# A change to a kernel

A Trainium2 kernel in raw Bass. Each change is traced through the code before it is run; then its result is given, and at the end why.

## The inputs

From the reference program:

~~~python
kernel_name = 'mk_decoder_postln_d1_seqx_r8_24f122'
~~~

The reference program's inputs, by name, type and shape:

~~~text
x: float32 [16, 128, 256]
ctx_512: float32 [16, 128, 64]
L0_attn_Wqkv_w: float32 [288, 256]
L0_attn_Wqkv_b: float32 [288]
L0_attn_out_w: float32 [256, 256]
L0_attn_out_b: float32 [256]
L0_ffn_gate_w: float32 [256, 8]
L0_ffn_base_gate_up: float32 [256, 1024]
L0_ffn_base_down: float32 [512, 256]
L0_ffn_expert_gate_up: float32 [8, 256, 1024]
L0_ffn_expert_down: float32 [8, 512, 256]
~~~

## The kernel

This version passes the check below. Parts that the changes do not touch are left out, as marked.

~~~python
from contextlib import ExitStack
import numpy as np
import concourse.bass as bass
from concourse import mybir
F32 = mybir.dt.float32
F32R = mybir.dt.float32r
BF16 = mybir.dt.bfloat16
ALU = mybir.AluOpType
ACT = mybir.ActivationFunctionType
AX = mybir.AxisListType
B, S, D = 16, 128, 256
HEADS, HD = 16, 16
XKV, XG, XD = 8, 4, 8
INNER, EXPERTS = 512, 8
P = 128
# ... lines 16 to 18 left out
SCALE_S = float(HD) ** -0.5
SCALE_X = float(XD) ** -0.5
# ... lines 21 to 24 left out
SLOTS = SORTED + SORTED % 2
# ... lines 26 to 31 left out
HALF = 2 * INNER + INNER // P // 2 * D
AHEAD = 3
HT_RING = 5
PIECE = 512
PIECES = HALF // PIECE
# ... lines 37 to 62 stand in the diff
    ("s_split", 0, 4), ("c_keys", 0, 1), ("x_bias", 0, 2), ("base_split", 0, 2),
]
SP_ORDER = [
    ("load_xT", 0, 4), ("load_ctx", 0, 2), ("load_base", 0, 2), ("load_x", 0, 2),
    ("store_w", 0, 0), ("load_w", 0, 3), ("store_x2", 0, -2),
]
DELTAS = [d for order in (PE_ORDER, ACT_ORDER, DVE_ORDER, POOL_ORDER, SP_ORDER) for _, _, d in order]
FIRST_STEP, LAST_STEP = -max(DELTAS), B - 1 - min(DELTAS)
UNROLL = 4
# ... lines 72 to 89 stand in the diff
class Seq:
    def __init__(self, off, i=None, stride=2):
        self.off, self.i, self.stride = off, i, stride
    def at(self, per, plus=0):
        v = per * self.off + plus
        return v if self.i is None else self.i * (self.stride * per) + v
    def back(self, n):
        return Seq(self.off - n, self.i, self.stride)
    @property
    def odd(self):
# ... lines 100 to 103 left out
def wait(eng, sem, seq, per=1, upto=None):
    assert seq.i is None or seq.exists
    if seq.exists:
        eng.wait_ge(sem, seq.at(per, per if upto is None else upto))
class Ring:
# ... lines 109 to 113 left out
    def slot(self, stage, unit, seq, part=0):
        n = self._at(stage, unit, part)
        return ((seq.off - self.uses[n][3]) * len(self.uses) + n) % self.slots
    def wait_free(self, eng, sems, stage, unit, seq, part=0):
        n = self._at(stage, unit, part)
        at = (seq.off - self.uses[n][3]) * len(self.uses) + n
        while True:
            at -= self.slots
            step, m = divmod(at, len(self.uses))
            _, _, _, delta, name, per, upto = self.uses[m]
            if step + delta < -2 * len(self.uses):
                return
            before = Seq(step + delta, seq.i, seq.stride)
            assert seq.i is None or before.exists
            if before.exists:
                eng.wait_ge(sems[name], before.at(per, upto))
                return
def rings():
    score, prob, summed, misc = [], [], [], []
# ... lines 133 to 146 stand in the diff
def decoder_layer(nc, x, xT, ctx, ctxT, wqkvT, bqkv, woT, bo, gate_w, base_gu, base_down, expert_w, consts, routing, out):
    x2 = nc.dram_tensor("x2", (B * S, D), F32, kind="Internal").ap()
    shared = nc.dram_tensor("chosen_y", (CHOICES * B * S, D), F32, kind="Internal").ap()
    split = nc.dram_tensor("split_w", (EXPERTS, 4 * PIECES, P, PIECE), F32, kind="Internal").ap()
    with ExitStack() as both:
        def sb(name, shape, dt=F32, scope=both):
            return scope.enter_context(nc.sbuf_tensor(name, shape, dt))
# ... lines 154 to 157 left out
        ident = sb("ident", [P, P])
# ... lines 159 to 170 left out
def attention(nc, x, xT, ctx, ctxT, wqkvT, bqkv, woT, bo, consts, stream, ident, eps, base_gu, base_down,
              gate_w, gate, base_hi, base_lo, base_dn, base_loaded, base_split, expert_w, split, split_stored, xT2, x2, x2_stored,
              logits):
    score_ring, prob_ring, sum_ring, misc_ring = rings()
    with ExitStack() as scope:
        def sb(name, shape, dt=F32):
            return scope.enter_context(nc.sbuf_tensor(name, shape, dt))
        def two(name, shape, dt=F32):
            return [sb(f"{name}{p}", shape, dt) for p in range(2)]
        scores = scope.enter_context(nc.psum_tensor("scores", [P, 2, 1024], F32))
        sums = scope.enter_context(nc.psum_tensor("sums", [P, 2, 512], F32))
        misc = scope.enter_context(nc.psum_tensor("misc", [P, 2, 512], F32))
# ... lines 183 to 191 left out
        xT_in, x_in = two("xT_in", [P, 2, S]), two("x_in", [P, D])
        ctxT_in, ctx_in = two("ctxT_in", [96, 2, S]), two("ctx_in", [P, XKV * XD])
        xT_hi, xT_lo = two("xT_hi", [P, 2, S], F32R), two("xT_lo", [P, 2, S], F32R)
        x_bias = two("x_bias", [P, D])
        qkv = sb("qkv", [P, QKV])
# ... lines 197 to 206 stand in the diff
        rows_c = sb("rows_c", [P, 8, 96], F32R)
# ... lines 208 to 217 stand in the diff
        norm = {k: dict(stats=sb(f"stats_{k}", [P, 6]), mv=sb(f"mv_{k}", [P, 2]), ln=sb(f"ln_{k}", [P, 1]),
                        r=sb(f"r_{k}", [P, 1]), t=sb(f"t_{k}", [P, 3])) for k in "sc"}
        raw_base = sb("raw_base", [P, 2, 2 * INNER])
        raw_w, halves = two("raw_w", [P, HALF]), two("halves", [P, 2, HALF], F32R)
        names = """w_high w_low x2_turned x2_read x2_logit x2_logit_read base_high consts_loaded weights_loaded w_hi w_split wo_split tables values_set
            xT_hi_set xT_split x_biased s_qkv_full s_qkv_read s_rows_hi s_rows_lo s_q_full s_q_read s_k_full s_k_read
            s_max_full s_max_read s_shift_full s_shift_read s_main_full s_exp s_summed s_sum_read
            s_out_full s_den_set s_ctx s_ctx_full s_ctx_hi s_ctx_read s_res_full s_res_read s_stats s_mv s_ln s_rsqrt0
            s_newton x1_set
            ctx_k_hi ctx_k_lo ctx_k_set ctx_v_set c_rows_hi c_rows_lo c_q_full c_q_read c_max_full c_max_read c_shift_full
            c_shift_read c_main_full c_exp c_summed c_sum_read c_out_full c_den_set c_ctx c_res
            c_stats c_mv c_ln c_rsqrt0 c_newton x2_set""".split()
        sem = {n: scope.enter_context(nc.semaphore(n)) for n in names}
        xT_loaded = [scope.enter_context(nc.semaphore(f"xT_loaded{p}")) for p in range(2)]
        x_loaded = [scope.enter_context(nc.semaphore(f"x_loaded{p}")) for p in range(2)]
        ctx_loaded = [scope.enter_context(nc.semaphore(f"ctx_loaded{p}")) for p in range(2)]
        w_loaded = [scope.enter_context(nc.semaphore(f"w_loaded{p}")) for p in range(2)]
# ... lines 235 to 240 stand in the diff
                    seq = Seq(s + delta, i, UNROLL)
                    if seq.exists:
                        stages[stage](seq, unit)
            for s in range(FIRST_STEP, LAST_STEP + 1):
                step(s)
        def wait_loaded(eng, sems, seq, loads=1):
            v = 16 * loads * (seq.off // 2 + 1)
            eng.wait_ge(sems[seq.odd], v if seq.i is None else seq.i * (8 * loads * seq.stride) + v)
        block = scope.enter_context(nc.Block())
        @block.sync
        def _(sp):
# ... lines 252 to 257 left out
            def load_xT(seq, unit):
                tokens = bass.ds(seq.at(S), S)
                wait(sp, sem["xT_split"], seq.back(2))
                sp.dma_start(xT_in[seq.odd][:], xT.rearrange("(k p) t -> p k t", p=P)[:, :, tokens])\
                    .then_inc(xT_loaded[seq.odd], 16)
                if seq.i is None and seq.off == 0:
                    load_wo()
            def load_x(seq, unit):
                tokens = bass.ds(seq.at(S), S)
                wait(sp, sem["x_biased"], seq.back(2))
                sp.dma_start(x_in[seq.odd][:], x[tokens, :]).then_inc(x_loaded[seq.odd], 16)
            def load_ctx(seq, unit):
                tokens = bass.ds(seq.at(S), S)
                wait(sp, sem["ctx_k_lo"], seq.back(2))
                wait(sp, sem["ctx_v_set"], seq.back(2))
                sp.dma_start(ctxT_in[seq.odd][:], ctxT[:, :, tokens]).then_inc(ctx_loaded[seq.odd], 16)
                sp.dma_start(ctx_in[seq.odd][:], ctx[tokens, :]).then_inc(ctx_loaded[seq.odd], 16)
# ... lines 275 to 279 left out
            def load_w(seq, unit):
                wait(sp, sem["w_low"], seq.back(2), 3)
                sp.dma_start(raw_w[seq.odd][:], expert_w[seq.off]).then_inc(w_loaded[seq.odd], 16)
            def store_w(seq, unit):
                wait(sp, sem["w_low"], seq, 3)
                for part in range(2):
                    at = PIECES * (2 * part + seq.odd)
                    sp.dma_start(split[seq.off // 2, at:at + PIECES].rearrange("c p n -> p c n"),
                                 f32(halves[seq.odd][:, part, :]).rearrange("p (c n) -> p c n", n=PIECE)).then_inc(split_stored[seq.odd], 16)
# ... lines 289 to 296 left out
        def _(pool):
            for p in range(2):
                pool.memset(v_s[p][:], 0.0)
                zero = pool.memset(v_c[p][:], 0.0)
            zero.then_inc(sem["values_set"], 1)
# ... lines 302 to 308 stand in the diff
                wait(pool, sem["xT_hi_set"], seq)
                pool.tensor_tensor(xT_lo[p][:], xT_in[p][:], f32(xT_hi[p][:]), ALU.subtract).then_inc(sem["xT_split"], 1)
                if seq.i is None and seq.off == 0:
                    pool.wait_ge(sem["w_hi"], 2)
# ... lines 313 to 321 left out
            def bias(seq, unit):
                p = seq.odd
# ... lines 324 to 326 left out
                wait(pool, sem["s_res_read"], seq.back(2))
                pool.tensor_tensor(x_bias[p][:], x_in[p][:], b_o[:], ALU.add).then_inc(sem["x_biased"], 1)
            def c_keys(seq, unit):
                p = seq.odd
                wait(pool, sem["ctx_k_lo"], seq)
                wait(pool, sem["c_main_full"], seq.back(2), 4)
                for a in range(2):
                    ins = pool.tensor_tensor(
                        k_c[p][0:96, a], f32(k_split[:, a, :]).unsqueeze(1).broadcast_to([96, 4, S]),
                        blk_c[0:96].unsqueeze(2).broadcast_to([96, 4, S]), ALU.mult)
                ins.then_inc(sem["ctx_k_set"], 1)
            run(pool, POOL_ORDER, dict(s_split=s_split, x_bias=bias, c_keys=c_keys, base_split=split_base))
        @block.scalar
        def _(act):
            def c_keys(seq, unit):
                p = seq.odd
                wait_loaded(act, ctx_loaded, seq, 2)
                wait(act, sem["ctx_k_set"], seq.back(1))
                act.copy(k_split[:], ctxT_in[p][:]).then_inc(sem["ctx_k_hi"], 1)
# ... lines 346 to 353 stand in the diff
                wait_loaded(act, xT_loaded, seq)
                wait(act, sem["s_qkv_full"], seq.back(2))
                act.copy(xT_hi[p][:], xT_in[p][:]).then_inc(sem["xT_hi_set"], 1)
                if seq.i is None and seq.off == 0:
                    act.wait_ge(wo_loaded, 32)
                    act.copy(wo_hi[:], raw_wo[:]).then_inc(sem["w_hi"], 1)
            def s_rows(seq, unit):
# ... lines 361 to 367 stand in the diff
                act.copy(rows_s[:, 8, 0:64].rearrange("p (r d) -> p r d", d=HD), qkv[:, D:D + HD].unsqueeze(1).broadcast_to([P, 4, HD]))
                act.copy(v_s[p][:, 0:HD], qkv[:, D + HD:QKV]).then_inc(sem["s_rows_hi"], 1)
            def s_turn(seq, unit):
                wait(act, sem["s_main_full"], seq.back(2), 2)
                for u in range(2):
                    n = misc_ring.slot("s_turn", 0, seq, u)
                    wait(act, sem["s_q_full"], seq, 2, u + 1)
                    act.copy(q_s[seq.odd][0:96, 4 * u:4 * u + 4, :], misc[0:96, n, :].rearrange("p (n t) -> p n t", n=4))\
                        .then_inc(sem["s_q_read"], 1)
            def exp_unit(stage, scores_stage, unit, seq, per, scale, full, exped):
                n, m = score_ring.slot(scores_stage, unit, seq), prob_ring.slot(stage, unit, seq)
                wait(act, sem[full], seq, per, unit + 1)
                prob_ring.wait_free(act, sem, stage, unit, seq)
                act.activation(prob[:, m, :], scores[:, n, :], ACT.Exp, scale=scale).then_inc(sem[exped], 1)
            def s_exp(seq, unit):
                exp_unit("s_exp", "s_main", unit, seq, 2, SCALE_S, "s_main_full", "s_exp")
# ... lines 384 to 398 stand in the diff
                wait(act, sem["s_res_full"], seq.back(1))
                act.copy(ctxT_hi[:], misc[:, n, 0:2 * S].rearrange("p (k t) -> p k t", k=2)).then_inc(sem["s_ctx_hi"], 1)
            def log(k, seq):
                wait(act, sem[f"{k}_mv"], seq)
                wait(act, sem[f"{k}_rsqrt0"], seq.back(1))
                act.activation(norm[k]["ln"][:], norm[k]["mv"][:, 1:2], ACT.Ln, bias=eps[:]).then_inc(sem[f"{k}_ln"], 1)
            def rsqrt(k, seq):
                wait(act, sem[f"{k}_ln"], seq)
                wait(act, sem[f"{k}_newton"], seq.back(1), 3)
                act.activation(norm[k]["r"][:], norm[k]["ln"][:], ACT.Exp, scale=-0.5).then_inc(sem[f"{k}_rsqrt0"], 1)
            def s_log(seq, unit):
                log("s", seq)
            def s_rsqrt(seq, unit):
# ... lines 412 to 414 left out
            def c_rsqrt(seq, unit):
                rsqrt("c", seq)
            def c_rows(seq, unit):
                wait(act, sem["x1_set"], seq)
                wait(act, sem["c_q_full"], seq.back(1), 2)
                for part in (0, 2):
                    for a in range(2):
                        ins = act.copy(
                            rows_c[:, 4 * a:4 * a + 4, 32 * part:32 * part + 32].rearrange("p g (j d) -> p g j d", j=4),
                            x1[seq.off % UNROLL][:, P * a:P * a + P].rearrange("p (j g d) -> p g j d", j=4, g=4))
                ins.then_inc(sem["c_rows_hi"], 1)
            def c_turn(seq, unit):
                wait(act, sem["c_main_full"], seq.back(2), 4)
# ... lines 428 to 432 left out
            def w_high(seq, unit):
                p, n = seq.odd, HALF // 2
                wait_loaded(act, w_loaded, seq)
                if unit == 0 and seq.off >= 2:
                    wait_loaded(act, split_stored, seq.back(2), 2)
                act.copy(halves[p][:, 0, n * unit:n * unit + n], raw_w[p][:, n * unit:n * unit + n]).then_inc(sem["w_high"], 1)
            def x2_logit(seq, unit):
                n = misc_ring.slot("x2_logit", 0, seq)
                wait(act, sem["x2_logit"], seq)
                act.copy(logits[:, seq.off, :], misc[:, n, 0:EXPERTS]).then_inc(sem["x2_logit_read"], 1)
# ... lines 443 to 449 left out
            act.copy(wqkv_hi[:], raw_wqkv[:]).then_inc(sem["w_hi"], 1)
            act.wait_ge(sem["tables"], 1)
            act.wait_ge(sem["values_set"], 2)
            run(act, ACT_ORDER, dict(s_split=s_split, s_rows=s_rows, s_turn=s_turn, s_exp=s_exp, s_read=s_read,
                                     s_proj=s_proj, s_log=s_log, s_rsqrt=s_rsqrt, c_keys=c_keys, c_values=c_values, c_rows=c_rows,
                                     c_turn=c_turn, c_exp=c_exp, c_read=c_read, c_log=c_log, c_rsqrt=c_rsqrt, x2_read=x2_read, w_high=w_high, x2_logit=x2_logit))
        @block.vector
        def _(dve):
# ... lines 458 to 467 left out
            for p in range(2):
                dve.tensor_copy(k_s[p][96:128], blk_s[96:128].unsqueeze(2).broadcast_to([32, 2, S]))
                for a in range(2):
                    ins = dve.tensor_copy(k_c[p][96:128, a], blk_c[96:128].unsqueeze(2).broadcast_to([32, 4, S]))
            ins.then_inc(sem["tables"], 1)
            def s_bias(seq, unit):
                n = misc_ring.slot("s_qkv", 0, seq)
                wait(dve, sem["s_qkv_full"], seq)
                wait(dve, sem["s_rows_lo"], seq.back(1))
                dve.tensor_tensor(qkv[:], misc[:, n, 0:QKV], b_qkv[:], ALU.add).then_inc(sem["s_qkv_read"], 1)
            def s_rows(seq, unit):
# ... lines 479 to 485 left out
            def s_turn(seq, unit):
                n = misc_ring.slot("s_turn", 0, seq, 2)
                wait(dve, sem["s_k_full"], seq)
                wait(dve, sem["s_main_full"], seq.back(2), 2)
                dve.tensor_tensor(k_s[seq.odd][0:96], misc[0:96, n, 0:S].unsqueeze(1).broadcast_to([96, 2, S]),
                                  blk_s[0:96].unsqueeze(2).broadcast_to([96, 2, S]), ALU.mult).then_inc(sem["s_k_read"], 1)
            def row_max(stage, unit, seq, per, full, read, out_, shifted):
                n = score_ring.slot(stage, unit, seq)
                wait(dve, sem[full], seq, per, unit + 1)
                if unit == 0:
                    wait(dve, sem[shifted], seq.back(1))
                dve.tensor_reduce(out_[:, 8 * unit:8 * unit + 8], scores[:, n, :].rearrange("p (h k) -> p h k", k=S),
                                  AX.X, ALU.max).then_inc(sem[read], 1)
            def s_max(seq, unit):
                row_max("s_max", unit, seq, 2, "s_max_full", "s_max_read", max_s, "s_shift_full")
            def c_max(seq, unit):
                row_max("c_max", unit, seq, 4, "c_max_full", "c_max_read", max_c, "c_shift_full")
            def shift_rows(stage, seq, q, neg, full, read):
                n = misc_ring.slot(stage, 0, seq)
                wait(dve, sem[full], seq)
                dve.tensor_tensor(q[seq.odd][96:128], misc[0:32, n, 0:S].unsqueeze(1).broadcast_to([32, 8, S]),
                                  neg.unsqueeze(2).broadcast_to([32, 8, S]), ALU.mult).then_inc(sem[read], 1)
            def s_shift(seq, unit):
# ... lines 509 to 529 stand in the diff
                dve.tensor_tensor(ctxT_lo[:], misc[:, n, 0:2 * S].rearrange("p (k t) -> p k t", k=2), f32(ctxT_hi[:]),
                                  ALU.subtract).then_inc(sem["s_ctx_read"], 1)
            def s_res(seq, unit):
                n = misc_ring.slot("s_res", 0, seq)
                wait(dve, sem["s_res_full"], seq)
                wait(dve, sem["x_biased"], seq)
                wait(dve, sem["x1_set"], seq.back(2))
                dve.tensor_tensor(pre1[seq.odd][:], misc[:, n, 0:D], x_bias[seq.odd][:], ALU.add).then_inc(sem["s_res_read"], 1)
            def s_stats(seq, unit):
                wait(dve, sem["s_res_read"], seq)
                stats("s", seq, pre1[seq.odd])
            def c_stats(seq, unit):
                wait(dve, sem["c_res"], seq)
                stats("c", seq, pre2[seq.odd])
            def stats(k, seq, pre):
                wait(dve, sem[f"{k}_mv"], seq.back(1))
# ... lines 546 to 550 left out
            def mean_var(k, seq):
                wait(dve, sem[f"{k}_newton"], seq.back(1), 3)
                wait(dve, sem[f"{k}_ln"], seq.back(1))
                wait(dve, sem["x1_set" if k == "s" else "x2_set"], seq.back(1))
# ... lines 555 to 557 left out
            def newton(k, seq, unit):
                r, t, mv, done = norm[k]["r"], norm[k]["t"], norm[k]["mv"], sem[f"{k}_newton"]
                if unit == 0:
                    wait(dve, sem[f"{k}_rsqrt0"], seq)
                    wait(dve, sem["x1_set" if k == "s" else "x2_set"], seq.back(1))
                    dve.tensor_scalar(t[:, 0:1], mv[:, 1:2], EPS, r[:], ALU.add, ALU.mult).then_inc(done, 1)
                elif unit == 1:
                    wait(dve, done, seq, 3, 1)
                    dve.tensor_scalar(t[:, 1:2], t[:, 0:1], r[:], -0.5, ALU.mult, ALU.mult).then_inc(done, 1)
                else:
                    wait(dve, done, seq, 3, 2)
                    dve.scalar_tensor_tensor(t[:, 2:3], t[:, 1:2], 1.5, r[:], ALU.add, ALU.mult).then_inc(done, 1)
# ... lines 570 to 573 left out
            def s_ln(seq, unit):
                wait(dve, sem["s_newton"], seq, 3)
                if seq.i is not None or seq.off >= UNROLL:
                    wait(dve, sem["c_res"], seq.back(UNROLL))
                dve.tensor_scalar(x1[seq.off % UNROLL][:], pre1[seq.odd][:], norm["s"]["mv"][:, 0:1], norm["s"]["t"][:, 2:3],
                                  ALU.subtract, ALU.mult).then_inc(sem["x1_set"], 1)
            def c_keys(seq, unit):
                p = seq.odd
                wait(dve, sem["ctx_k_hi"], seq)
                dve.tensor_tensor(k_split[64:96], ctxT_in[p][64:96], f32(k_split[64:96]), ALU.subtract).then_inc(sem["ctx_k_lo"], 1)
            def c_rows(seq, unit):
                wait(dve, sem["c_rows_hi"], seq)
                for a in range(2):
                    ins = dve.tensor_tensor(
                        rows_c[:, 4 * a:4 * a + 4, 32:64].rearrange("p g (j d) -> p g j d", j=4),
                        x1[seq.off % UNROLL][:, P * a:P * a + P].rearrange("p (j g d) -> p g j d", j=4, g=4),
                        f32(rows_c[:, 4 * a:4 * a + 4, 0:32]).rearrange("p g (j d) -> p g j d", j=4), ALU.subtract)
                ins.then_inc(sem["c_rows_lo"], 1)
            def w_low(seq, third):
                p, n = seq.odd, HALF // 3
                if third == 0:
# ... lines 595 to 617 stand in the diff
            def c_ln(seq, unit):
                wait(dve, sem["c_newton"], seq, 3)
                dve.tensor_scalar(stream[:, bass.ds(seq.at(1), 1), :].squeeze(1), pre2[seq.odd][:], norm["c"]["mv"][:, 0:1],
                                  norm["c"]["t"][:, 2:3], ALU.subtract, ALU.mult).then_inc(sem["x2_set"], 1)
            dve.wait_ge(sem["values_set"], 2)
            dve.wait_ge(sem["weights_loaded"], 32)
            run(dve, DVE_ORDER, dict(s_bias=s_bias, s_rows=s_rows, s_turn=s_turn, s_max=s_max, s_shift=s_shift, s_out=s_out,
                                     s_proj=s_proj, s_res=s_res, s_ln=s_ln, c_keys=c_keys, c_rows=c_rows, c_max=c_max,
                                     c_shift=c_shift, c_out=c_out, c_res=c_res, c_ln=c_ln, s_den=s_den, c_den=c_den, s_stats=s_stats,
                                     c_stats=c_stats, s_aggr=s_aggr, c_aggr=c_aggr, s_newton=s_newton, c_newton=c_newton, w_low=w_low))
        @block.tensor
        def _(pe):
# ... lines 630 to 633 left out
            def s_qkv(seq, unit):
                p, n = seq.odd, misc_ring.slot("s_qkv", 0, seq)
                wait(pe, sem["xT_split"], seq)
                misc_ring.wait_free(pe, sem, "s_qkv", 0, seq)
# ... lines 638 to 641 left out
            def s_turn(seq, unit):
# ... lines 643 to 645 left out
                for u in range(2):
                    n = misc_ring.slot("s_turn", 0, seq, u)
                    misc_ring.wait_free(pe, sem, "s_turn", 0, seq, u)
# ... lines 649 to 652 left out
                misc_ring.wait_free(pe, sem, "s_turn", 0, seq, 2)
                pe.transpose(misc[0:96, n, 0:S].bitcast(F32R), rows_s[:, 8, :], ident_r[:]).then_inc(sem["s_k_full"], 1)
            def s_max(seq, unit):
# ... lines 656 to 658 left out
                score_ring.wait_free(pe, sem, "s_max", unit, seq)
                for bank in range(2):
                    at = 512 * bank
                    pe.matmul(scores[:, n, at:at + 512], ident_b[:], mask_qk[:], start=True, stop=False)
                    for v in range(2):
                        mm = pe.matmul(scores[:, n, at + 256 * v:at + 256 * v + 256], q_s[p][0:96, 4 * unit + 2 * bank + v, :],
                                       k_s[p][0:96], start=False, stop=(v == 1))
                mm.then_inc(sem["s_max_full"], 1)
            def shift(stage, seq, maxima, read, per, full):
                n = misc_ring.slot(stage, 0, seq)
                wait(pe, sem[read], seq, per)
                misc_ring.wait_free(pe, sem, stage, 0, seq)
                pe.transpose(misc[0:32, n, 0:S], maxima[:], ident[:]).then_inc(sem[full], 1)
            def s_shift(seq, unit):
                shift("s_shift", seq, max_s, "s_max_read", 2, "s_shift_full")
            def c_shift(seq, unit):
                shift("c_shift", seq, max_c, "c_max_read", 4, "c_shift_full")
            def s_main(seq, b):
                p, n = seq.odd, score_ring.slot("s_main", b, seq)
                wait(pe, sem["s_shift_read"], seq)
                score_ring.wait_free(pe, sem, "s_main", b, seq)
                for bank in range(2):
                    at = 512 * bank
                    pe.matmul(scores[:, n, at:at + 512], ident_b[:], mask_kq[:], start=True, stop=False)
# ... lines 683 to 702 stand in the diff
            def c_out(seq, a):
# ... lines 704 to 710 stand in the diff
                mm.then_inc(sem["s_ctx_full"], 1)
            def s_res(seq, unit):
                n = misc_ring.slot("s_res", 0, seq)
                wait(pe, sem["s_ctx_read"], seq)
                if seq.i is None and seq.off == 0:
                    pe.wait_ge(sem["wo_split"], 1)
                misc_ring.wait_free(pe, sem, "s_res", 0, seq)
                for k in range(2):
                    mm = three(misc[:, n, 0:D], ctxT_hi[:, k, :], ctxT_lo[:, k, :], wo_hi[:, k, :], wo_lo[:, k, :],
                               k == 0, k == 1)
                mm.then_inc(sem["s_res_full"], 1)
            def c_turn(seq, unit):
                wait(pe, sem["c_rows_lo"], seq)
                for u in range(2):
                    n = misc_ring.slot("c_turn", 0, seq, u)
                    misc_ring.wait_free(pe, sem, "c_turn", 0, seq, u)
                    for j in range(4):
                        mm = pe.transpose(misc[0:96, n, S * j:S * j + S].bitcast(F32R), rows_c[:, 4 * u + j, :], ident_r[:])
                    mm.then_inc(sem["c_q_full"], 1)
            def c_max(seq, unit):
                p, n = seq.odd, score_ring.slot("c_max", unit, seq)
                wait(pe, sem["c_q_read"], seq, 2, unit // 2 + 1)
                wait(pe, sem["ctx_k_set"], seq)
                score_ring.wait_free(pe, sem, "c_max", unit, seq)
# ... lines 735 to 738 left out
            def c_main(seq, unit):
                p, n, a = seq.odd, score_ring.slot("c_main", unit, seq), unit // 2
                wait(pe, sem["c_shift_read"], seq)
                score_ring.wait_free(pe, sem, "c_main", unit, seq)
                for v in range(2):
# ... lines 744 to 760 stand in the diff
                wait(pe, sem["x2_set"], seq)
                misc_ring.wait_free(pe, sem, "x2_turn", 0, seq)
                for k in range(2):
                    mm = pe.transpose(misc[:, n, S * k:S * k + S], stream[:, seq.off, P * k:P * k + P], ident[:])
                mm.then_inc(sem["x2_turned"], 1)
            def x2_logit(seq, unit):
                n = misc_ring.slot("x2_logit", 0, seq)
# ... lines 768 to 770 left out
                misc_ring.wait_free(pe, sem, "x2_logit", 0, seq)
                for k in range(2):
                    mm = pe.matmul(misc[:, n, 0:EXPERTS], xT2[:, k, S * seq.off:S * seq.off + S], gate[:, k, :], start=(k == 0), stop=(k == 1))
                mm.then_inc(sem["x2_logit"], 1)
            pe.wait_ge(sem["w_split"], 1)
            run(pe, PE_ORDER, dict(s_qkv=s_qkv, s_turn=s_turn, s_max=s_max, s_shift=s_shift, s_main=s_main, s_sum=s_sum, s_out=s_out,
                         s_proj=s_proj, s_res=s_res, c_turn=c_turn, c_max=c_max, c_shift=c_shift, c_main=c_main,
                         c_sum=c_sum, c_out=c_out, x2_turn=x2_turn, x2_logit=x2_logit))
def experts(nc, split, split_stored, routing, x2, x2_stored, shared, stream, xT2, eps, ident, logits, base_hi, base_lo, base_dn,
            base_loaded, base_split, out):
    with ExitStack() as scope:
        def sb(name, shape, dt=F32):
            return scope.enter_context(nc.sbuf_tensor(name, shape, dt))
        def two(name, shape, dt=F32):
            return [sb(f"{name}{p}", shape, dt) for p in range(2)]
# ... lines 786 to 800 left out
        at = 2 * P + SLOTS
        before = cst[:, at:at + EXPERTS * EXPERTS].rearrange("p (n m) -> p n m", m=EXPERTS)
# ... lines 803 to 828 left out
        slot = {n: sb(f"found_{n}", [P, SLOTS]) for n in "lane id none".split()}
# ... lines 830 to 839 left out
        sem = {n: scope.enter_context(nc.semaphore("b_" + n)) for n in names}
# ... lines 841 to 934 left out
        def _(act):
            def group_high(g):
                if g >= 2:
                    act.wait_ge(sem["up_full"], use_of("base", g - 2, CHUNKS - 1) + 1)
                act.copy(xg_hi[g % 2][:], xT2[:, :, GROUP * g:GROUP * g + GROUP]).then_inc(sem["xg_hi"], 1)
# ... lines 940 to 943 left out
            def turn(j):
# ... lines 945 to 947 left out
                act.copy(hT[:, j % 2, 0, :], hiddenT[:].rearrange("p a b -> p (a b)")).then_inc(sem["hT_hi"], 1)
            def turn_rows(j):
# ... lines 950 to 952 left out
                act.copy(sT_hi[j % 2][:], turned[:, 0:2 * P].rearrange("p (k s) -> p k s", k=2)).then_inc(sem["turned_hi"], 1)
# ... lines 954 to 978 left out
            for n, (a, b) in enumerate(NORM_PARTS):
                act.wait_ge(sem["mv_set"], n + 1)
                act.activation(lnv[:, a:b], mv[:, a:b, 1:2].squeeze(2), ACT.Ln, bias=eps[:]).then_inc(sem["ln_set"], 1)
# ... lines 982 to 984 left out
                for t in range(a, HALVES[n]):
                    ins = act.activation(stream[:, t, :], stream[:, t, :], ACT.Identity, bias=shift[:, t:t + 1], scale=rstd[:, t:t + 1])
                    if t in ACT_STORES:
                        ins.then_inc(sem["normed_act"], 1)
        @block.vector
        def _(dve):
            done = [0]
            def then(ins):
                done[0] += 1
                ins.then_inc(sem["step"], 1)
# ... lines 995 to 1040 left out
            def hot_lanes():
                dve.tensor_tensor(lane_hot[:], lanes.unsqueeze(1).broadcast_to([P, PICKS, P]),
                                  place["lane"][:].unsqueeze(2).broadcast_to([P, PICKS, P]), ALU.is_equal).then_inc(sem["hot_set"], 1)
# ... lines 1044 to 1067 left out
            def multiply(u):
# ... lines 1069 to 1079 left out
                dve.tensor_tensor(into, silu[u % 2][:], inner[:, u % 2, 1, :], ALU.mult).then_inc(sem["hidden_set"], 1)
# ... lines 1081 to 1096 left out
            def add_shares(t):
# ... lines 1098 to 1101 left out
                for c in range(CHOICES):
                    dve.scalar_tensor_tensor(stream[:, t, :], picked(c)[:, t, :], share[:, c, t:t + 1], stream[:, t, :], ALU.mult, ALU.add)\
                        .then_inc(sem["summed"], 1)
                    dve.wait_ge(sem["summed"], CHOICES * t + c + 1)
                dve.bn_stats(stats[:, t, :], stream[:, t, :]).then_inc(sem["aggr"], 1)
            chain = [0]
            def link(ins):
                chain[0] += 1
                ins.then_inc(sem["newton"], 1)
                dve.wait_ge(sem["newton"], chain[0])
            def variance(n):
                a, b = NORM_PARTS[n]
                dve.wait_ge(sem["aggr"], b)
                for t in range(a, b):
                    ins = dve.bn_aggr(mv[:, t, :], stats[:, t, :])
                ins.then_inc(sem["mv_set"], 1)
# ... lines 1118 to 1126 left out
            def scale(n, a, b):
                for t in range(a, b):
                    ins = dve.tensor_scalar(stream[:, t, :], stream[:, t, :], mv[:, t, 0:1], rstd[:, t:t + 1], ALU.subtract, ALU.mult)
                ins.then_inc(sem["normed"], 1)
# ... lines 1131 to 1200 left out
        def _(pe):
# ... lines 1202 to 1227 left out
            def base_half(g, c, h):
                u, at = use_of("base", g, c), INNER * h + P * c
# ... lines 1230 to 1291 left out
            def outer(j):
                o = outs.index(("sorted", j))
                into = y_bank(o)
                def w(part, c):
                    at = 2 * INNER + D * (c % 2)
# ... lines 1297 to 1341 left out
def constants():
# ... lines 1343 to 1347 left out
    at = 3 * P
# ... lines 1349 to 1372 left out
def kernel(x, ctx_512, L0_attn_Wqkv_w, L0_attn_Wqkv_b, L0_attn_out_w, L0_attn_out_b, L0_ffn_gate_w,
# ... lines 1374 to 1386 left out
    args = [nc.dram_tensor(n, a.shape, mybir.dt.from_np(a.dtype), kind="ExternalInput").ap() for n, a in arrays.items()]
    args.append(nc.dram_tensor("out", (B * S, D), F32, kind="ExternalOutput").ap())
# ... lines 1389 to 1391 left out
~~~

## The check

Each version is built for the chip and then run in the instruction-level simulator with its race detector on. The run must end, and the outputs must be finite and agree with the reference within bounds. A version can fail by a data race, a semaphore race, a deadlock, NaN or inf, wrong values, a read of memory that it has not written, or a refusal by the build. The simulator fills memory that was never written with NaN and refuses most reads of bytes that still belong to an earlier tile.

## Change 1, to the kernel above

~~~diff
--- before.py
+++ after.py
@@ -37,26 +37,26 @@
 ROUTE_COLS = 2 * P + SLOTS + EXPERTS * EXPERTS + PICKS + 1 + EXPERTS
 PE_ORDER = [
     ("s_proj", 0, 1), ("c_max", 2, 0), ("s_main", 0, 2), ("s_turn", 0, 3), ("c_max", 3, 0), ("s_res", 0, 1),
-    ("c_sum", 1, -1), ("s_main", 1, 2), ("c_shift", 0, 0), ("c_sum", 2, -1), ("s_max", 0, 3), ("c_sum", 3, -1),
-    ("c_main", 0, 0), ("c_out", 0, -1), ("s_sum", 0, 2), ("c_main", 1, 0), ("c_out", 1, -1), ("s_max", 1, 3),
-    ("c_turn", 0, 1), ("c_main", 2, 0), ("s_out", 0, 2), ("c_max", 0, 1), ("s_qkv", 0, 4), ("s_sum", 1, 2),
-    ("s_shift", 0, 3), ("c_main", 3, 0), ("s_out", 1, 2), ("c_max", 1, 1), ("c_sum", 0, 0),
+    ("c_sum", 0, -1), ("s_main", 1, 2), ("c_shift", 0, 0), ("s_max", 0, 3), ("c_sum", 1, -1),
+    ("c_main", 0, 0), ("c_main", 1, 0), ("c_out", 0, -1), ("s_max", 1, 3),
+    ("c_turn", 0, 1), ("c_main", 2, 0), ("c_max", 0, 1), ("s_qkv", 0, 4), ("s_sum", 0, 2),
+    ("s_shift", 0, 3), ("c_main", 3, 0), ("s_out", 0, 2), ("c_max", 1, 1),
     ("x2_logit", 0, -3), ("x2_turn", 0, -2),
 ]
 ACT_ORDER = [
     ("s_proj", 0, 1), ("c_keys", 0, 1), ("s_turn", 0, 3), ("s_exp", 0, 2), ("c_log", 0, -2),
-    ("s_split", 0, 4), ("c_read", 0, -1), ("c_rsqrt", 0, -2), ("s_exp", 1, 2), ("s_log", 0, 1),
-    ("s_rsqrt", 0, 1), ("w_high", 0, 2), ("c_read", 1, -1), ("c_rows", 0, 1), ("c_exp", 0, 0), ("s_read", 0, 2),
-    ("c_exp", 1, 0), ("c_turn", 0, 1), ("c_exp", 2, 0), ("c_values", 0, 1), ("w_high", 1, 2), ("s_read", 1, 2),
+    ("s_split", 0, 4), ("c_rsqrt", 0, -2), ("s_exp", 1, 2), ("s_log", 0, 1),
+    ("s_rsqrt", 0, 1), ("w_high", 0, 2), ("c_read", 0, -1), ("c_rows", 0, 1), ("c_exp", 0, 0),
+    ("c_exp", 1, 0), ("c_turn", 0, 1), ("c_exp", 2, 0), ("c_values", 0, 1), ("w_high", 1, 2), ("s_read", 0, 2),
     ("c_exp", 3, 0), ("s_rows", 0, 4), ("x2_logit", 0, -3), ("x2_read", 0, -2),
 ]
 DVE_ORDER = [
-    ("s_den", 1, 1), ("s_out", 1, 1), ("c_max", 1, 0), ("s_rows", 0, 3), ("s_proj", 0, 1),
+    ("s_den", 0, 1), ("s_out", 0, 1), ("c_max", 1, 0), ("s_rows", 0, 3), ("s_proj", 0, 1),
     ("c_max", 2, 0), ("c_aggr", 0, -2), ("c_keys", 0, 1), ("s_turn", 0, 3), ("c_max", 3, 0),
     ("s_res", 0, 1), ("s_stats", 0, 1), ("s_aggr", 0, 1), ("c_newton", 0, -2), ("c_shift", 0, 0), ("s_newton", 0, 1),
     ("s_newton", 1, 1), ("c_newton", 1, -2), ("s_newton", 2, 1), ("c_newton", 2, -2), ("s_ln", 0, 1), ("s_max", 0, 3),
-    ("c_ln", 0, -2), ("w_low", 0, 1), ("c_rows", 0, 1), ("w_low", 1, 1), ("c_den", 0, -1), ("c_den", 1, -1), ("c_out", 0, -1), ("c_out", 1, -1),
-    ("s_max", 1, 3), ("c_res", 0, -1), ("s_den", 0, 2), ("c_stats", 0, -1), ("s_out", 0, 2), ("c_max", 0, 1), ("s_bias", 0, 4), ("w_low", 2, 1),
+    ("c_ln", 0, -2), ("w_low", 0, 1), ("c_rows", 0, 1), ("w_low", 1, 1), ("c_den", 0, -1), ("c_out", 0, -1),
+    ("s_max", 1, 3), ("c_res", 0, -1), ("c_stats", 0, -1), ("c_max", 0, 1), ("s_bias", 0, 4), ("w_low", 2, 1),
     ("s_shift", 0, 3),
 ]
 POOL_ORDER = [
@@ -72,18 +72,18 @@
 LOOP_FROM = 2 - min(DELTAS)
 LOOP_STEPS = (B - max(DELTAS) - LOOP_FROM) // UNROLL * UNROLL
 SCORE_USE = {"s_max": ("s_max_read", 2), "s_main": ("s_exp", 2), "c_max": ("c_max_read", 4), "c_main": ("c_exp", 4)}
-PROB_USE = {"s_exp": ("s_summed", 2), "c_exp": ("c_summed", 4)}
-SUM_USE = {"s_sum": ("s_sum_read", 2), "c_sum": ("c_sum_read", 2)}
+PROB_USE = {"s_exp": ("s_summed", 1), "c_exp": ("c_summed", 2)}
+SUM_USE = {"s_sum": ("s_sum_read", 1), "c_sum": ("c_sum_read", 1)}
 MISC_USE = {
     "s_qkv": [("s_qkv_read", 1, 1)],
     "s_turn": [("s_q_read", 2, 1), ("s_q_read", 2, 2), ("s_k_read", 1, 1)],
     "s_shift": [("s_shift_read", 1, 1)],
-    "s_out": [("s_ctx", 2, None)],
+    "s_out": [("s_ctx", 1, 1)],
     "s_proj": [("s_ctx_read", 1, 1)],
     "s_res": [("s_res_read", 1, 1)],
     "c_turn": [("c_q_read", 2, 1), ("c_q_read", 2, 2)],
     "c_shift": [("c_shift_read", 1, 1)],
-    "c_out": [("c_ctx", 2, None)],
+    "c_out": [("c_ctx", 1, 1)],
     "x2_turn": [("x2_read", 1, 1)],
     "x2_logit": [("x2_logit_read", 1, 1)],
 }
@@ -133,14 +133,14 @@
     for stage, unit, delta in ACT_ORDER:
         if stage in PROB_USE:
             name, per = PROB_USE[stage]
-            prob.append((stage, unit, 0, delta, name, per, unit + 1))
+            prob.append((stage, unit, 0, delta, name, per, unit // 2 + 1))
     for stage, unit, delta in PE_ORDER:
         if stage in SCORE_USE:
             name, per = SCORE_USE[stage]
             score.append((stage, unit, 0, delta, name, per, unit + 1))
-        if stage == "s_sum" or stage == "c_sum" and unit % 2 == 0:
+        if stage in SUM_USE and unit == 0:
             name, per = SUM_USE[stage]
-            summed.append((stage, unit, 0, delta, name, per, (unit if stage == "s_sum" else unit // 2) + 1))
+            summed.append((stage, unit, 0, delta, name, per, 1))
         for part, (name, per, upto) in enumerate(MISC_USE.get(stage, [])):
             misc.append((stage, unit, part, delta, name, per, unit + 1 if upto is None else upto))
     return Ring(2, score), Ring(4, prob), Ring(2, summed), Ring(2, misc)
@@ -197,10 +197,10 @@
         rows_s = sb("rows_s", [P, 9, 96], F32R)
         q_s = two("q_s", [P, 8, S], F32R)
         k_s = two("k_s", [P, 2, S], F32R)
-        v_s = two("v_s", [P, 64])
+        v_s = two("v_s", [P, 32])
         max_s = sb("max_s", [P, 32])
-        sumT_s = sb("sumT_s", [P, 2, 512])
-        rden_s = sb("rden_s", [P, 2, 8])
+        sumT_s = sb("sumT_s", [P, 512])
+        rden_s = sb("rden_s", [P, 16])
         ctx_s = two("ctx_s", [P, D])
         ctxT_hi, ctxT_lo = sb("ctxT_hi", [P, 2, S], F32R), sb("ctxT_lo", [P, 2, S], F32R)
         pre1, x1 = two("pre1_", [P, D]), [sb(f"x1_{p}", [P, D]) for p in range(UNROLL)]
@@ -208,10 +208,10 @@
         q_c = two("q_c", [P, 8, S], F32R)
         k_split = sb("k_split", [96, 2, S], F32R)
         k_c = two("k_c", [P, 2, 4, S], F32R)
-        v_c = two("v_c", [P, 2, 128])
+        v_c = two("v_c", [P, 2 * 144])
         max_c = sb("max_c", [P, 32])
-        sumT_c = sb("sumT_c", [P, 2, 512])
-        rden_c = sb("rden_c", [P, 2, 16])
+        sumT_c = sb("sumT_c", [P, 512])
+        rden_c = sb("rden_c", [P, 32])
         ctx_c = sb("ctx_c", [P, D])
         pre2 = two("pre2_", [P, D])
         prob = sb("prob", [P, 4, 1024])
@@ -235,6 +235,8 @@
         wo_loaded = scope.enter_context(nc.semaphore("wo_loaded"))
         def f32(ap):
             return ap.bitcast(F32)
+        def value_places(v):
+            return v[:].rearrange("p (a c) -> p a c", a=2)[:, :, 0:128].rearrange("p a (j s) -> p a j s", j=4)
         def run(eng, order, stages):
             def step(s, i=None):
                 for stage, unit, delta in order:
@@ -302,7 +304,7 @@
             pool.wait_ge(sem["values_set"], 1)
             for p in range(2):
                 pool.memset(v_s[p][:, HD:HD + 1], 1.0)
-                one = pool.memset(v_c[p][:].rearrange("p a (j s) -> p a j s", j=4)[:, :, :, XD:XD + 1], 1.0)
+                one = pool.memset(value_places(v_c[p])[:, :, :, XD:XD + 1], 1.0)
             one.then_inc(sem["values_set"], 1)
             def s_split(seq, unit):
                 p = seq.odd
@@ -346,8 +348,8 @@
             def c_values(seq, unit):
                 p = seq.odd
                 wait_loaded(act, ctx_loaded, seq, 2)
-                wait(act, sem["c_summed"], seq.back(2), 4)
-                act.copy(v_c[p][:].rearrange("p a (j s) -> p a j s", j=4)[:, :, :, 0:XD],
+                wait(act, sem["c_summed"], seq.back(2), 2)
+                act.copy(value_places(v_c[p])[:, :, :, 0:XD],
                          ctx_in[p][:].rearrange("p (a j d) -> p a j d", a=2, j=4)).then_inc(sem["ctx_v_set"], 1)
             def s_split(seq, unit):
                 p = seq.odd
@@ -361,7 +363,7 @@
                 p = seq.odd
                 wait(act, sem["s_qkv_read"], seq)
                 wait(act, sem["s_k_full"], seq.back(1))
-                wait(act, sem["s_summed"], seq.back(2), 2)
+                wait(act, sem["s_summed"], seq.back(2))
                 q = qkv[:, 0:D].rearrange("p (n c) -> p n c", c=32)
                 act.copy(rows_s[:, 0:8, 0:32], q)
                 act.copy(rows_s[:, 0:8, 64:96], q)
@@ -384,15 +386,15 @@
             def c_exp(seq, unit):
                 exp_unit("c_exp", "c_main", unit, seq, 4, SCALE_X, "c_main_full", "c_exp")
             def s_read(seq, unit):
-                n = sum_ring.slot("s_sum", unit, seq)
-                wait(act, sem["s_summed"], seq, 2, unit + 1)
-                wait(act, sem["s_out_full"], seq.back(1), 2, unit + 1)
-                act.copy(sumT_s[:, unit, :], sums[:, n, :]).then_inc(sem["s_sum_read"], 1)
+                n = sum_ring.slot("s_sum", 0, seq)
+                wait(act, sem["s_summed"], seq)
+                wait(act, sem["s_out_full"], seq.back(1))
+                act.copy(sumT_s[:], sums[:, n, :]).then_inc(sem["s_sum_read"], 1)
             def c_read(seq, a):
-                n = sum_ring.slot("c_sum", 2 * a, seq)
-                wait(act, sem["c_summed"], seq, 4, 2 * a + 2)
-                wait(act, sem["c_out_full"], seq.back(1), 2, a + 1)
-                act.copy(sumT_c[:, a, :], sums[:, n, :]).then_inc(sem["c_sum_read"], 1)
+                n = sum_ring.slot("c_sum", 0, seq)
+                wait(act, sem["c_summed"], seq, 2)
+                wait(act, sem["c_out_full"], seq.back(1))
+                act.copy(sumT_c[:], sums[:, n, :]).then_inc(sem["c_sum_read"], 1)
             def s_proj(seq, unit):
                 n = misc_ring.slot("s_proj", 0, seq)
                 wait(act, sem["s_ctx_full"], seq)
@@ -509,21 +511,23 @@
                 shift_rows("s_shift", seq, q_s, neg_s, "s_shift_full", "s_shift_read")
             def c_shift(seq, unit):
                 shift_rows("c_shift", seq, q_c, neg_c, "c_shift_full", "c_shift_read")
-            def s_den(seq, b):
-                n = misc_ring.slot("s_out", b, seq)
-                part = misc[:, n, :].rearrange("p (i h s) -> p i h s", i=4, h=2)
-                wait(dve, sem["s_out_full"], seq, 2, b + 1)
-                wait(dve, sem["s_ctx"], seq.back(1), 2, b + 1)
-                dve.reciprocal(rden_s[:, b, :].rearrange("p (h i) -> p i h", h=2), part[:, :, :, HD:HD + 1].squeeze(3))\
+            def s_den(seq, unit):
+                n = misc_ring.slot("s_out", 0, seq)
+                wait(dve, sem["s_out_full"], seq)
+                wait(dve, sem["s_ctx"], seq.back(1))
+                dve.reciprocal(rden_s[:], misc[:, n, :].rearrange("p (m s) -> p m s", s=32)[:, :, HD:HD + 1].squeeze(2))\
                     .then_inc(sem["s_den_set"], 1)
-            def s_out(seq, b):
-                n = misc_ring.slot("s_out", b, seq)
-                part = misc[:, n, :].rearrange("p (i h s) -> p h i s", i=4, h=2)
-                wait(dve, sem["s_den_set"], seq, 2, b + 1)
+            def s_out(seq, unit):
+                n = misc_ring.slot("s_out", 0, seq)
+                part = misc[:, n, :].rearrange("p (i h b s) -> p i h b s", i=4, h=2, b=2)
+                wait(dve, sem["s_den_set"], seq)
                 wait(dve, sem["s_ctx_full"], seq.back(2))
-                dve.tensor_tensor(ctx_s[seq.odd][:].rearrange("p (h i b d) -> p h i b d", h=2, b=2, d=HD)[:, :, :, b, :],
-                                  part[:, :, :, 0:HD], rden_s[:, b, :].rearrange("p (h i) -> p h i", h=2).unsqueeze(3)
-                                  .broadcast_to([P, 2, 4, HD]), ALU.mult).then_inc(sem["s_ctx"], 1)
+                for g in range(2):
+                    ins = dve.tensor_tensor(ctx_s[seq.odd][:, P * g:P * g + P].rearrange("p (i b d) -> p i b d", i=4, b=2),
+                                            part[:, :, g, :, 0:HD],
+                                            rden_s[:].rearrange("p (i h b) -> p i h b", i=4, h=2)[:, :, g, :].unsqueeze(3)
+                                            .broadcast_to([P, 4, 2, HD]), ALU.mult)
+                ins.then_inc(sem["s_ctx"], 1)
             def s_proj(seq, unit):
                 n = misc_ring.slot("s_proj", 0, seq)
                 wait(dve, sem["s_ctx_hi"], seq)
@@ -595,23 +599,25 @@
                     wait(dve, sem["w_high"], seq, 2)
                 dve.tensor_tensor(halves[p][:, 1, n * third:n * third + n], raw_w[p][:, n * third:n * third + n],
                                   f32(halves[p][:, 0, n * third:n * third + n]), ALU.subtract).then_inc(sem["w_low"], 1)
-            def c_den(seq, a):
-                n = misc_ring.slot("c_out", a, seq)
-                part = misc[:, n, :].rearrange("p (g j s) -> p g j s", g=4, j=4)
-                wait(dve, sem["c_out_full"], seq, 2, a + 1)
-                wait(dve, sem["c_ctx"], seq.back(1), 2, a + 1)
-                dve.reciprocal(rden_c[:, a, :].rearrange("p (g j) -> p g j", g=4), part[:, :, :, XD:XD + 1].squeeze(3))\
+            def c_den(seq, unit):
+                n = misc_ring.slot("c_out", 0, seq)
+                wait(dve, sem["c_out_full"], seq)
+                wait(dve, sem["c_ctx"], seq.back(1))
+                dve.reciprocal(rden_c[:], misc[:, n, :].rearrange("p (m s) -> p m s", s=16)[:, :, XD:XD + 1].squeeze(2))\
                     .then_inc(sem["c_den_set"], 1)
-            def c_out(seq, a):
-                n = misc_ring.slot("c_out", a, seq)
-                part = misc[:, n, :].rearrange("p (g j s) -> p g j s", g=4, j=4)
-                wait(dve, sem["c_den_set"], seq, 2, a + 1)
+            def c_out(seq, unit):
+                n = misc_ring.slot("c_out", 0, seq)
+                part = misc[:, n, :].rearrange("p (g j a s) -> p g j a s", g=4, j=4, a=2)
+                wait(dve, sem["c_den_set"], seq)
                 wait(dve, sem["c_res"], seq.back(1))
-                dve.tensor_tensor(ctx_c[:, P * a:P * a + P].rearrange("p (j g d) -> p g j d", j=4, g=4), part[:, :, :, 0:XD],
-                                  rden_c[:, a, :].rearrange("p (g j) -> p g j", g=4).unsqueeze(3).broadcast_to([P, 4, 4, XD]),
-                                  ALU.mult).then_inc(sem["c_ctx"], 1)
+                for a in range(2):
+                    ins = dve.tensor_tensor(
+                        ctx_c[:, P * a:P * a + P].rearrange("p (j g d) -> p g j d", j=4, g=4), part[:, :, :, a, 0:XD],
+                        rden_c[:].rearrange("p (g j a) -> p g j a", g=4, j=4)[:, :, :, a].unsqueeze(3).broadcast_to([P, 4, 4, XD]),
+                        ALU.mult)
+                ins.then_inc(sem["c_ctx"], 1)
             def c_res(seq, unit):
-                wait(dve, sem["c_ctx"], seq, 2)
+                wait(dve, sem["c_ctx"], seq)
                 wait(dve, sem["x1_set"], seq)
                 wait(dve, sem["x2_set"], seq.back(2))
                 dve.tensor_tensor(pre2[seq.odd][:], ctx_c[:], x1[seq.off % UNROLL][:], ALU.add).then_inc(sem["c_res"], 1)
@@ -683,20 +689,23 @@
                     mm = pe.matmul(scores[:, n, at:at + 512], k_s[p][:, b, :], q_s[p][:, 4 * bank:4 * bank + 4, :],
                                    start=False, stop=True)
                 mm.then_inc(sem["s_main_full"], 1)
-            def s_sum(seq, b):
-                p, n, m = seq.odd, sum_ring.slot("s_sum", b, seq), prob_ring.slot("s_exp", b, seq)
-                wait(pe, sem["s_exp"], seq, 2, b + 1)
+            def s_sum(seq, unit):
+                p, n = seq.odd, sum_ring.slot("s_sum", 0, seq)
+                wait(pe, sem["s_exp"], seq, 2)
                 wait(pe, sem["s_rows_hi"], seq)
-                sum_ring.wait_free(pe, sem, "s_sum", b, seq)
+                sum_ring.wait_free(pe, sem, "s_sum", 0, seq)
                 for h in range(2):
-                    mm = pe.matmul(sums[64 * h:64 * h + 64, n, :], v_s[p][:], prob[:, m, 512 * h:512 * h + 512], start=True, stop=True)
+                    for b in range(2):
+                        at = 64 * h + 32 * b
+                        mm = pe.matmul(sums[at:at + 32, n, :], v_s[p][:], prob[:, prob_ring.slot("s_exp", b, seq), 512 * h:512 * h + 512],
+                                       start=True, stop=True)
                 mm.then_inc(sem["s_summed"], 1)
             def turn_sums(stage, seq, unit, source, read, full):
                 n = misc_ring.slot(stage, unit, seq)
-                wait(pe, sem[read], seq, 2, unit + 1)
+                wait(pe, sem[read], seq)
                 misc_ring.wait_free(pe, sem, stage, unit, seq)
                 for j in range(4):
-                    mm = pe.transpose(misc[:, n, S * j:S * j + S], source[:, unit, S * j:S * j + S], ident[:])
+                    mm = pe.transpose(misc[:, n, S * j:S * j + S], source[:, S * j:S * j + S], ident[:])
                 mm.then_inc(sem[full], 1)
             def s_out(seq, b):
                 turn_sums("s_out", seq, b, sumT_s, "s_sum_read", "s_out_full")
@@ -704,7 +713,7 @@
                 turn_sums("c_out", seq, a, sumT_c, "c_sum_read", "c_out_full")
             def s_proj(seq, unit):
                 n = misc_ring.slot("s_proj", 0, seq)
-                wait(pe, sem["s_ctx"], seq, 2)
+                wait(pe, sem["s_ctx"], seq)
                 misc_ring.wait_free(pe, sem, "s_proj", 0, seq)
                 for k in range(2):
                     mm = pe.transpose(misc[:, n, S * k:S * k + S], ctx_s[seq.odd][:, P * k:P * k + P], ident[:])
@@ -744,17 +753,16 @@
                     mm = pe.matmul(scores[:, n, 512 * v:512 * v + 512], k_c[p][:, a, 2 * (unit % 2) + v, :],
                                    q_c[p][:, 4 * a:4 * a + 4, :], start=True, stop=True)
                 mm.then_inc(sem["c_main_full"], 1)
-            def c_sum(seq, unit):
-                p, a, m = seq.odd, unit // 2, prob_ring.slot("c_exp", unit, seq)
-                n = sum_ring.slot("c_sum", 2 * a, seq)
-                wait(pe, sem["c_exp"], seq, 4, unit + 1)
+            def c_sum(seq, a):
+                p, n = seq.odd, sum_ring.slot("c_sum", 0, seq)
+                wait(pe, sem["c_exp"], seq, 4, 2 * a + 2)
                 wait(pe, sem["ctx_v_set"], seq)
-                if unit % 2 == 0:
-                    sum_ring.wait_free(pe, sem, "c_sum", unit, seq)
-                for v in range(2):
-                    j = 2 * (unit % 2) + v
-                    mm = pe.matmul(sums[32 * j:32 * j + 32, n, :], v_c[p][:, a, 32 * j:32 * j + 32], prob[:, m, 512 * v:512 * v + 512],
-                                   start=True, stop=True)
+                if a == 0:
+                    sum_ring.wait_free(pe, sem, "c_sum", 0, seq)
+                for j in range(4):
+                    m, v = prob_ring.slot("c_exp", 2 * a + j // 2, seq), j % 2
+                    mm = pe.matmul(sums[32 * j:32 * j + 32, n, :], v_c[p][:, P * a + 32 * j:P * a + 32 * j + 32],
+                                   prob[:, m, 512 * v:512 * v + 512], start=(a == 0), stop=(a == 1))
                 mm.then_inc(sem["c_summed"], 1)
             def x2_turn(seq, unit):
                 n = misc_ring.slot("x2_turn", 0, seq)
~~~

### Trace

1. The diff, hunk by hunk.
   - Orders: PE, ACT and DVE lists drop to two `c_sum`, and one each of `c_out`, `s_sum`, `s_out`, `c_read`, `s_read`, `s_den`, `c_den`.
   - `PROB_USE`, `SUM_USE`, `MISC_USE`: counts per sequence shrink.
   - `rings()`: `unit // 2 + 1` for prob; one use per stage for sums.
   - Buffers: `v_s` 32 wide, `v_c` 288 wide, `sumT_*` and `rden_*` single.
   - `value_places`; Pool ones; ACT `c_values`, `s_rows`, `s_read`, `c_read`.
   - DVE `s_den`, `s_out`, `c_den`, `c_out`, `c_res`; PE `s_sum`, `turn_sums`, `s_proj`, `c_sum`.

2. Does `v_c` give the right stationary blocks? `value_places` puts head (a, j) at column 144a+32j, with its one at +8. Block a=0 reads 32j..32j+31: values at 0..7, one at 8, the rest zero. Block a=1 reads 128+32j..: for j=0, columns 128..159, where 128..143 are the gap and values begin at 144, local 16, one at 24. For j=3, 224..255 holds values at 240..247 and the one at 248. The gap and tails are zero by `pool.memset(v_c[p][:], 0.0)` over all 288 columns. The last column read is 255. So row 32j+16a+d holds head (a, j), and the other half adds zero.

3. Does accumulation over a survive? `start=(a == 0), stop=(a == 1)` writes quadrant j, all 512 columns of one bank. The Trainium skill's PSUM page says a first matmul clears bits over its bank and the quadrants written, so the four starts touch four separate quadrants. Between `c_sum` 0 and 1, PE runs `s_main`, `c_shift`, `s_max`, which write `scores` and `misc`. Nothing reopens the `sums` bank, so a=1 adds.

4. Which banks? The sum ring now has uses [`c_sum` delta -1, `s_sum` delta 2]. `slot` is ((off-delta)*2+n)%2 = n: `c_sum` always bank 0, `s_sum` bank 1. `wait_free` goes back two uses, to the same stage one sequence earlier, and waits on `c_sum_read` or `s_sum_read` with per 1. `c_read` copies only after `wait(act, sem["c_summed"], seq, 2)`, after both halves. Collision between PE and ACT is closed both ways.

5. Self layout. `at = 64 * h + 32 * b`: starts 0, 32, 64, 96, each 32 rows, so all 128 partitions of the bank are written before `sumT_s` copies it. After four transposes, column 128i+64h+32b+s matches `(i h b s)`. `rden_s` index m = 4i+2h+b fits `(i h b)`, 16 entries. Output for g=h is 128g+32i+16b+d, the old `(h i b d)` order. Operands are [P,4,2,16] with one PSUM input; legal on VectorE.

6. Cross layout. Column 128g+32j+16a+s matches `(g j a s)`: 4*4*2*16=512. `rden_c` m=8g+2j+a has 32 entries. Output `(j g d)` within 128a is the old order. `m, v = prob_ring.slot("c_exp", 2 * a + j // 2, seq), j % 2` inverts `j = 2 * (unit % 2) + v`. Values agree.

7. Prob ring, six uses over four slots. At step t, `s_exp` 0 is use 6t; going back four gives `c_exp` 0 of t-1, freed by `c_summed` upto 1. `s_exp` 1 frees on the same. `c_exp` 0 and 1 go back to `c_exp` 2 and 3 of t-1, upto 2. `c_exp` 2 and 3 go back to `s_exp` 0 and 1 of this step, i.e. `s_summed` of sequence t+2. Each count names the matmul set that reads that slot. Across an unroll of four, 24 uses keep slots fixed.

8. Does `c_exp` 2 waiting for `s_summed` form a cycle? PE before `s_sum`: `c_main` 2 needs `c_exp` 1; `c_max` 0 needs `c_q_read` from ACT `c_turn`, issued before `c_exp` 2, and `s_max_read` of unit 1 from DVE; `s_qkv` needs `c_q_read` too. `s_sum` needs both `s_exp`, done earlier. None needs `c_exp` 2. Then `c_main` 3 needs `c_exp` 2, and `s_out` needs `s_read`, which ACT issues before `c_exp` 3. No cycle.

9. `s_exp` 0 waits for `c_sum` 0. PE reaches it after `s_res`, which needs `s_proj` and `s_turn` reads, both ahead of `s_exp` 0 on ACT. `c_exp` 0 waits for `c_sum` 1, behind `s_max` 0, whose slot 0 follows `c_max` 3, read early by DVE. `c_out` follows `c_main` 1, which needs `s_max_read`; DVE gets there after `s_ln`, fed by ACT `s_rsqrt`, before `c_read`. `c_den` then waits for `c_out`, with `c_rows` on both engines already issued. Closed.

10. Misc ring: 14 uses: `s_proj` 0, `s_turn` 1–3, `s_res` 4, `c_shift` 5, `c_out` 6, `c_turn` 7–8, `s_qkv` 9, `s_shift` 10, `s_out` 11, `x2_logit` 12, `x2_turn` 13. The total is even, so the slot is n%2. `c_turn` part 1 waits for `c_ctx` from DVE `c_out`, reachable. `x2_turn` waits for `s_ctx` of sequence t+2, made by DVE at the head of step t+1; DVE's step t ends on `s_shift` and `s_bias`, whose PE producers precede `x2_turn`. No cycle. `s_out` waits for `s_qkv_read`, after `c_max` 0 on DVE; fine.

11. First and last trips. Missing earlier uses make `wait_free` step back further: at the start `s_exp` 0 falls to `s_exp` two steps before. Loop steps start at 2+3=5 and there are (16-4-5)//4*4=4, so sequences run from 2 to 12 and earlier uses such as x2 sequence 1 exist.

12. Remaining reuse. `s_rows` waits `s_summed` back 2 before `v_s`; `c_values` waits 2 per sequence; `s_read` and `c_read` wait `*_out_full` back 1 before `sumT`; `s_den` and `c_den` wait `*_ctx` back 1; `ctx_s` waits `s_ctx_full` back 2; `ctx_c` waits `c_res` back 1. The two-instruction `s_out` increments on its second; ScalarE, VectorE and GpSimd queues are strict FIFO by the Trainium skill's PSUM page, and the reciprocal's read is ordered by `s_den_set`. Every semaphore has one incrementing engine in the changed stages. Space: `v_c` grows 256 bytes, `v_s` shrinks 256, the sums shrink 4 KiB.

13. Weighing: no suspicion led to a fault. The riskiest new access is the a=1 matmul adding onto bank 0 a few stages after its start; `c_summed` at 2 before `c_read`, and `c_sum_read` before the next start, close it. The forecast is a pass, with residual risk in unseen lines.

Verdict before the run: it passes the check (chance of passing: 88 in 100).

### Result

The version passed the check. It also gave the right result on a Trainium2 chip.

## Why change 1 passed

A near version deadlocked:

~~~text
DeadlockException: Deadlock detected!
simulate(): machine quiescent with 16 timeline(s) still parked — deadlock:
  Core 0: PE waits for ACT, ACT waits for PE.
  Core 0: PE is stuck at I-3649 (Matmult, kernel.py:688): s_exp (Sem135) is 6 and must be >= 7. ACT I-628 (Activation, kernel.py:383) would add 1, but ACT is stuck at it; 25 more instructions would add to it.
  Core 0: ACT is stuck at I-628 (Activation, kernel.py:383): c_summed (Sem166) is 0 and must be >= 1. PE I-3661 (Matmult, kernel.py:764) would add 1, but comes 10 instructions after I-3649, where PE is stuck; 31 more instructions would add to it.
[cut]
~~~

From that version to this one:

~~~diff
--- before.py
+++ after.py
@@ -38,5 +38,5 @@
 PE_ORDER = [
     ("s_proj", 0, 1), ("c_max", 2, 0), ("s_main", 0, 2), ("s_turn", 0, 3), ("c_max", 3, 0), ("s_res", 0, 1),
-    ("s_main", 1, 2), ("c_shift", 0, 0), ("c_sum", 0, -1), ("s_max", 0, 3), ("c_sum", 1, -1),
+    ("c_sum", 0, -1), ("s_main", 1, 2), ("c_shift", 0, 0), ("s_max", 0, 3), ("c_sum", 1, -1),
     ("c_main", 0, 0), ("c_main", 1, 0), ("c_out", 0, -1), ("s_max", 1, 3),
     ("c_turn", 0, 1), ("c_main", 2, 0), ("c_max", 0, 1), ("s_qkv", 0, 4), ("s_sum", 0, 2),
~~~

The tightest place is the probability ring. It has six uses per step on four slots. For `s_exp` 0, four uses back is `c_exp` 0 of the previous step, now freed at `unit // 2 + 1`, that is `c_summed` 1 for that sequence. So `s_exp` 0 waits for `c_sum` 0, which stands at delta -1 in the same step.

On PE, `s_main` 1 goes two uses back in the score ring to `s_main` 0, so it waits for that same `s_exp` 0. `c_sum` 0 must therefore be issued ahead of `s_main` 1. This version has `("c_sum", 0, -1), ("s_main", 1, 2)` straight after `s_res`. ACT issues what `s_res` needs, `s_proj` and `s_turn`, before `s_exp` 0.

The near version put `s_main` 1 and `c_shift` first. Its message is that cycle in step 1: PE parks until `s_exp` reaches 7 (2*3+1, sequence 3, unit 0), while ACT's `s_exp` waits for `c_summed` 1 (sequence 0), whose matmul comes 10 instructions behind the parked one. The rule comes from the code, in-order queues plus `wait_free`; the message confirms it. The old kernel ran `("c_sum", 0, 0)` near the end of the previous step, ahead of only `x2_logit` and `x2_turn`.

The trace in hindsight. The forecast was right. Step 9 decided it: it asks whether `s_exp` 0 can wait for `c_sum` 0 and closes it by `c_sum` 0 coming after `s_res`, with ACT's `s_proj` and `s_turn` ahead. Step 7 had the ring count that makes the wait. Neither names the other half, that `s_main` 1 waits for `s_exp` 0, so the place where order mattered went unmarked. One step misreads the code: step 11 has loop steps that start at 5 with sequences 2 to 12, but the printed `run` goes `for s in range(FIRST_STEP, LAST_STEP + 1): step(s)`, so every step is unrolled in Python with `i` left at `None` and the loop figures play no part. That does no harm to the forecast, and no other false step was found in the printed lines. Steps 8 and 9 pass through stages such as PE `s_max` and `s_turn` whose opening lines are left out; the simulator's pass closes the deadlock doubt there. The right result on the chip agrees with the accumulation of step 3 and the layouts of steps 2, 5 and 6.

To carry over. When a change merges units and so moves which increment frees a ring slot, recompute each `wait_free` target and check that the freeing matmul stands on its queue before any instruction that waits for the stage refilling that slot.
